# A change to a kernel

A Trainium2 kernel in raw Bass. Each change is traced through the code before it is run; then its result is given, and at the end why.

## The inputs

The reference program's inputs, by name, type and shape:

~~~text
L0_attn_x: float32 [2, 1024, 128]
L0_attn_W_q: float32 [128, 128]
L0_attn_W_k: float32 [128, 128]
L0_attn_W_v: float32 [128, 128]
L0_attn_W_o: float32 [128, 128]
L0_ffn_ln_gamma: float32 [128]
L0_ffn_ln_beta: float32 [128]
L0_ffn_fc1_q: int32 [128, 512]
L0_ffn_fc1_scales: float32 [1, 512]
L0_ffn_fc1_bias: float32 [512]
L0_ffn_fc2_q: int32 [512, 128]
L0_ffn_fc2_scales: float32 [4, 128]
L0_ffn_fc2_bias: float32 [128]
L1_attn_ln_gamma: float32 [128]
L1_attn_ln_beta: float32 [128]
L1_attn_Wq: float32 [128, 128]
L1_attn_bq: float32 [128]
L1_attn_Wk: float32 [128, 128]
L1_attn_bk: float32 [128]
L1_attn_Wv: float32 [128, 128]
L1_attn_bv: float32 [128]
L1_attn_Wo: float32 [128, 128]
L1_attn_bo: float32 [128]
L1_attn_mu: float32 [1, 1, 1, 1]
L1_ffn_w_gate: int32 [384, 128]
L1_ffn_w_up: int32 [384, 128]
L1_ffn_w_down: int32 [128, 384]
L2_attn_norm1_g: float32 [128]
L2_attn_norm1_b: float32 [128]
L2_attn_qkv_w: float32 [384, 128]
L2_attn_proj_w: float32 [128, 128]
L2_attn_proj_b: float32 [128]
L2_attn_norm2_g: float32 [128]
L2_attn_norm2_b: float32 [128]
L2_attn_fc1_w: float32 [512, 128]
L2_attn_fc1_b: float32 [512]
L2_attn_fc2_w: float32 [128, 512]
L2_attn_fc2_b: float32 [128]
L2_ffn_gate_w: float32 [16, 128]
L2_ffn_gate_bias: float32 [16]
L2_ffn_gate_proj: float32 [16, 176, 128]
L2_ffn_up_proj: float32 [16, 176, 128]
L2_ffn_down_proj: float32 [16, 128, 176]
L2_ffn_shared_gate_w: float32 [352, 128]
L2_ffn_shared_up_w: float32 [352, 128]
L2_ffn_shared_down_w: float32 [128, 352]
L3_attn_Wq: float32 [128, 128]
L3_attn_bq: float32 [128]
L3_attn_Wk: float32 [128, 128]
L3_attn_bk: float32 [128]
L3_attn_Wv: float32 [128, 128]
L3_attn_bv: float32 [128]
L3_attn_Wo: float32 [128, 128]
L3_attn_bo: float32 [128]
L3_ffn_Wr: float32 [128, 8]
L3_ffn_br: float32 [8]
L3_ffn_W1: float32 [8, 128, 512]
L3_ffn_b1: float32 [8, 512]
L3_ffn_W2: float32 [8, 512, 128]
L3_ffn_b2: float32 [8, 128]
~~~

## The kernel

This version passes the check below. Parts that the changes do not touch are left out, as marked.

~~~python
import concourse.bass as bass
from concourse import mybir
from contextlib import ExitStack
F32 = mybir.dt.float32
BF16 = mybir.dt.bfloat16
F32R = mybir.dt.float32r
I32 = mybir.dt.int32
ALU = mybir.AluOpType
ACT = mybir.ActivationFunctionType
AX = mybir.AxisListType
P = 128
D = 128
B = 2
S = 1024
TOK = B * S
NT = TOK // P
CH = 512
# ... lines 18 to 23 left out
KT = S // P
QH = S // CH
# ... lines 26 to 37 left out
E2, I2, NS2 = 16, 176, 2
R2 = 25
HID2 = E2 * I2
# ... lines 41 to 51 left out
def sandwich(nc, x, w, cols, rows, rope, fc1q, fc2q, s2row, l1int, l2fc, r2w, r2b, moe2,
             r3b, moe3a, moe3b, consts, out):
    ctx = ExitStack()
    with ctx:
        def sb(name, shape, dt=F32):
            return ctx.enter_context(nc.sbuf_tensor(name, shape, dt))
        def sem(name):
            return ctx.enter_context(nc.semaphore(name))
# ... lines 60 to 84 left out
        ident = sb("ident", [P, P])
# ... lines 86 to 96 left out
        PS = ctx.enter_context(nc.psum_tensor("PS", [P, 8 * CH], F32))
        def bank(i, a=0, b=CH):
            return PS[:, i * CH + a:i * CH + b]
        Yp = PS[:, 4 * CH:8 * CH]
# ... lines 101 to 138 left out
        wx = nc.dram_tensor("wx", (E2, TOK), F32, kind="Internal").ap()
# ... lines 140 to 145 left out
        v_own = sem("v_own")
# ... lines 147 to 208 left out
        def dve_y(dve, own, e, c):
            e.wait_y(dve, c)
            if e.add is not None:
                own.wait()
                own.link(dve.scalar_tensor_tensor(out=chunk(XH, c), in0=bank(e.y_at[c]), scalar=e.add,
                                                  in1=chunk(XH, c), op0=ALU.mult, op1=ALU.add))
            dve_stats(dve, own, STY, MVY[:, e.slot], e.y_tile, c).then_inc(y_var, 1)
# ... lines 216 to 244 left out
        def dve_edge(dve, own, e, before=lambda c: None):
            for s in range(NC + 1):
                if s < NC:
                    before(s)
                if e.norm_y and s < NC:
                    dve_y(dve, own, e, s)
# ... lines 251 to 291 left out
        def act_turned(act, e, c):
            act.wait_ge(xt_ready, e.n_x(c))
            src = bank(e.t_at[c])
            if e.split:
                act.activation(chunk(XH, c), src, ACT.Copy)
                ins = act.activation(chunk(hR, c), src, ACT.Copy)
            elif e.bias is None:
                ins = act.activation(chunk(hT, c), src, ACT.Copy)
# ... lines 300 to 315 left out
        def pe_turn_x(pe, e, c):
            pe.wait_ge(xn_ready, e.n_x(c))
            for t in tiles(c):
                ins = pe.transpose(bank(e.t_at[c], t % TPC * D, t % TPC * D + D), tile(XN, t), ident[:, :])
# ... lines 320 to 326 left out
        A = {}
# ... lines 328 to 332 left out
        sems(1, COMMON + "fill s_mm s_act mul pv ot ot_free")
# ... lines 334 to 362 left out
        def pe_values(pe, L, c, vbias):
            if vbias is not None:
                pe_bias(pe, bank(4 + c), vbias, D)
            for t in tiles(c):
                dst = PS[:, 4 * CH + t * D:4 * CH + (t + 1) * D]
# ... lines 368 to 370 left out
        def act_values(act, L, c):
# ... lines 372 to 374 left out
            act.activation(dst[:, c // QH, :, k0:k0 + TPC, :],
                           bank(4 + c).rearrange("p (k g e) -> p g k e", k=TPC, g=HG), ACT.Copy)\
# ... lines 377 to 436 left out
        def act_part0(act, L, c):
            src, dst = QKF[c % 2], qk_parts(c)
            for m in range(2):
                act.wait_ge(A[L, "qf"], 2 * c + m + 1)
                act.activation(dst[m][:, 0], src[m], ACT.Copy).then_inc(A[L, "part0"], 1)
        def act_part1(act, L, c):
            src, dst = QKF[c % 2], qk_parts(c)
            for m in range(2):
                act.wait_ge(A[L, "res"], 2 * c + m + 1)
                act.activation(dst[m][:, 1], src[m], ACT.Copy).then_inc(A[L, "part1"], 1)
# ... lines 447 to 494 left out
        def pe_turn_out(pe, L, c, at):
            for t in tiles(c):
                ins = pe.transpose(bank(at, t % TPC * D, t % TPC * D + D), tile(AT, t), ident[:, :])
# ... lines 498 to 502 left out
        def pe_y(pe, t, pairs, bias, at=4 * CH, ready=None):
            dst = PS[:, at + t * D:at + (t + 1) * D]
            if bias is not None and t % TPC == 0:
                pe_bias(pe, PS[:, at + t * D:at + t * D + CH], bias, D)
# ... lines 507 to 511 left out
        def act_attention_end(act, L, at):
            for c in (2, 3):
                act.wait_ge(A[L, "aT"], c + 1)
                act.activation(chunk(hT, c), bank(at[c - 2]), ACT.Copy).then_inc(A[L, "aTs"], 1)
# ... lines 516 to 542 left out
        def pe_max(pe, slots, m):
# ... lines 544 to 555 left out
            for x in range(2):
                r = slice(64 * x, 64 * x + ROWS)
                ins = pe.matmul(PS[:, slot(k, x):slot(k, x) + n], q[r, p, qt * P:qt * P + P],
                                key[r, p, hi * CH:hi * CH + n], start=True, stop=not diag)
            for half in range(2 if diag else 0):
                at = n - P + half * 64
                for x in range(2):
                    r = slice(64 * x, 64 * x + 64)
                    ins = pe.matmul(PS[:, slot(k, x) + at:slot(k, x) + at + 64], MASKQ[half][r, :], EYE64[r, :],
                                    start=False, stop=half == 1)
            ins.then_inc(A[0, "a_mm"], 1)
        def dve_max(dve, slots, m):
# ... lines 568 to 575 left out
            src = PS[:, slot(k, 0):slot(k, 0) + 2 * CH].rearrange("p (x n) -> p x n", x=2)[:, :, 0:max_cols(j)]
# ... lines 577 to 590 left out
        def pe_max_turn(pe, slots, g):
# ... lines 592 to 594 left out
            pe.transpose(PS[:, slot(k, 0):slot(k, 0) + CH].bitcast(BF16)[0:NROW, 0:P],
                         NB[g % 2][:, :, :].rearrange("p t n -> p (t n)"), identb[:, :]).then_inc(A[0, "a_mm"], 1)
        def dve_max_rows(dve, slots, g):
# ... lines 598 to 601 left out
            dve.tensor_copy(MT[:, :], PS[:, slot(k, 0):slot(k, 0) + CH].bitcast(BF16)[0:NROW, 0:P])\
# ... lines 603 to 640 left out
        def pe_weighted(pe, t, part):
# ... lines 642 to 655 left out
            for h in range(HG):
                ins = pe.matmul(PS[32 * h:32 * h + VC, 6 * CH + a:6 * CH + b], Vg[g % 2][:, kt, h, :],
# ... lines 658 to 660 left out
        def act_out0(act, n):
# ... lines 662 to 665 left out
            act.activation(OS[:, :], bank(6), ACT.Copy).then_inc(A[0, "o_sb"], 1)
        def pe_out0(pe, slots, n):
# ... lines 668 to 670 left out
            for i in range(TPC):
                ins = pe.transpose(PS[:, slot(k, 0) + i * P:slot(k, 0) + i * P + P], OS[:, i * P:i * P + P],
                                   ident[:, :])
            ins.then_inc(A[0, "a_mm"], 1)
        def dve_out0(dve, slots, n):
# ... lines 676 to 678 left out
            v = PS[:, slot(k, 0):slot(k, 0) + CH].rearrange("p (i h e) -> p i h e", i=TPC, h=HG)
# ... lines 680 to 705 left out
        def dve_beside_attend0(dve, own, g, s):
# ... lines 707 to 714 left out
            if g == 7 and s in (1, 2):
                dve_y(dve, own, e, s - 1)
# ... lines 717 to 843 left out
        def pe_weighted1(pe, hf, kt):
# ... lines 845 to 850 left out
            for h in range(HG):
                f = HG * kt + h
                ins = pe.matmul(PS[32 * h:32 * h + VC, 6 * CH:7 * CH], Vg[g % 2][:, kt, h, :],
                                EX[:, f * CH:f * CH + CH], start=kt == 0, stop=kt == KT - 1)
            ins.then_inc(A[1, "pv"], 1)
        def pe_out1(pe, hf):
# ... lines 857 to 859 left out
            for i in range(TPC):
                ins = pe.transpose(bank(7, i * P, i * P + P), OS[:, i * P:i * P + P], ident[:, :])
            ins.then_inc(A[1, "ot"], 1)
# ... lines 863 to 897 left out
        def dve_beside_gated(dve, own, hf):
# ... lines 899 to 902 left out
            if hf in (10, 11):
                dve_y(dve, own, edges[3], hf - 10)
# ... lines 905 to 912 left out
        def act_gated(act):
            act.wait_ge(mu_rows, 1)
            act.activation(EMU, col("mu"), ACT.Exp).then_inc(mu_rows, 1)
            for n in range(4 * NG):
                hf, qh, second = n // 2, n // 2 % 2, n % 2
                for j in range(NTILE):
# ... lines 919 to 933 left out
                    act.activation(dst, PS[:, (v % 2) * GRP * CH:((v % 2) * GRP + b - a) * CH],
# ... lines 935 to 953 left out
        def dve_gated(dve, own):
            dve.wait_ge(A[1, "part2"], 2 * NC)
            dve_quotient_begin(dve, own, 0)
            for hf in range(QH * NG):
# ... lines 958 to 971 left out
                if hf:
                    dve.wait_ge(A[1, "ot"], hf)
                dve.tensor_copy(OS[:, :], bank(6)).then_inc(A[1, "o_sb"], 1)
                dve.wait_ge(A[1, "ot"], hf + 1)
# ... lines 976 to 1034 left out
        R2W = arena(3328, E2)
        R2B = arena(3344, E2)
# ... lines 1037 to 1224 left out
        def pe_linear_turn(pe, c):
            pe.wait_ge(A[4, "o"], 2 * c + 2)
            for t in tiles(c):
                ins = pe.transpose(bank(c % 2, t % TPC * D, t % TPC * D + D), tile(XN, t), ident[:, :])
# ... lines 1229 to 1318 left out
        def act_linear(act, c):
            for i in range(3):
# ... lines 1321 to 1323 left out
                if i:
                    t = TPC * c + 2 * (i - 1)
                    act.activation(VF[:, t:t + 2, 0:D], pair_view(src, 1), ACT.Copy)
# ... lines 1327 to 1348 left out
        def act_linear_turned(act, c):
            act.wait_ge(A[4, "aT"], c + 1)
            act.activation(chunk(hT, c), bank(c % 2), ACT.Copy).then_inc(A[4, "aTs"], 1)
# ... lines 1352 to 1444 left out
        VGF = VG_ALL[:, :, :, :, :].rearrange("p a k h e -> p (a k h e)")
# ... lines 1446 to 1461 left out
        def act_lin_features(act, c, part):
# ... lines 1463 to 1474 left out
            act.activation(t1, src[:, :, 0:D], ACT.Exp)
            act.activation(t2, src[:, :, 0:D], ACT.Relu).then_inc(A[6, "exp"], 1)
            if c == 2 and part == 0:
                act.wait_ge(A[6, "kv"], 1)
            t = TPC * c % KT + 2 * part
            act.activation(VF6[:, t:t + 2, :], src[:, :, D:2 * D], ACT.Copy).then_inc(A[6, "vf"], 1)
        def dve_lin_features(dve, c, part):
            b = c % QH
            if part == 0:
                dve.wait_ge(A[6, "exp"], 3 * c + 1)
                if c == 2:
                    dve.wait_ge(A[7, "htl"], 2)
                dve.scalar_tensor_tensor(out=QF6[:, b * CH:b * CH + CH], in0=TA6[0], scalar=1.0, in1=TA6[1],
                                         op0=ALU.min, op1=ALU.add).then_inc(A[6, "feat"], 1)
            t1, t2 = [x[:, 0:256] for x in (TA6 if part else TB6)]
            at = b * CH + part * 256
            dve.wait_ge(A[6, "exp"], 3 * c + 2 + part)
            dve.scalar_tensor_tensor(out=KF6[:, at:at + 256], in0=t1, scalar=1.0, in1=t2,
                                     op0=ALU.min, op1=ALU.add).then_inc(A[6, "feat"], 1)
        def pe_lin_kv(pe, b):
            pe.wait_ge(A[6, "feat"], 6 * b + 6)
            pe.wait_ge(A[6, "vf"], 4 * b + 4)
            for k in range(KT):
                ins = pe.matmul(bank(7, 0, D), KF6[:, k * D:k * D + D], VF6[:, k, :], start=k == 0, stop=k == KT - 1)
            ins.then_inc(A[6, "kv"], 1)
        def dve_lin_kv(dve, b):
            dve.wait_ge(A[6, "kv"], b + 1)
            if b:
                dve.wait_ge(A[6, "aT"], QH * b)
            dve.tensor_tensor(KVB6, bank(7, 0, D), BLOCKM, ALU.mult).then_inc(A[6, "kvb"], 1)
        def pe_lin_out(pe, b):
            pe.wait_ge(A[6, "kvb"], b + 1)
            for c in range(QH * b, QH * b + QH):
                k = c % QH
                pe.matmul(bank(6 + k), KVB6, QF6[:, k * CH:k * CH + CH], start=True, stop=True)\
                  .then_inc(A[6, "aT"], 1)
        def pe_lin_proj(pe, b):
            for c in range(QH * b, QH * b + QH):
                pe.wait_ge(A[6, "aTs"], c + 1)
                for t in tiles(c):
                    pe_y(pe, t, [(tile(hT, t), W[:, WM["o3"], :])], RW["bo3"], at=(6 + c % QH - c) * CH)
        def act_lin_out(act, b):
            for c in range(QH * b, QH * b + QH):
                act.wait_ge(A[6, "aT"], c + 1)
                act.activation(chunk(hT, c), bank(6 + c % QH), ACT.Copy).then_inc(A[6, "aTs"], 1)
        def dve_top_k(dve, own, vals, e, k, sel, best, tmp, nt=NT):
            a, b, c = tmp
            for t in range(nt):
                ins = dve.max(best[:, t, :], vals[:, t, :])
            own.link(ins)
            kth = best[:, :, k - 1:k].broadcast_to([P, nt, e])
            dve.tensor_tensor(sel, vals, kth, ALU.is_gt)
            own.link(dve.tensor_tensor(a, vals, kth, ALU.is_equal))
            own.mark(dve.tensor_reduce(out=best[:, :, 7:8], in_=sel, axis=AX.X, op=ALU.add))
        def dve_top_k_ties(dve, own, vals, e, k, sel, best, tmp, nt=NT):
            a, b, c = tmp
            own.wait()
            own.link(dve.tensor_scalar(best[:, :, 7:8], best[:, :, 7:8], -1.0, float(k), ALU.mult, ALU.add))
            src, dst, n = a, b, 1
            while n < e:
                dve.tensor_copy(dst[:, :, 0:n], src[:, :, 0:n])
                own.link(dve.tensor_tensor(dst[:, :, n:e], src[:, :, n:e], src[:, :, 0:e - n], ALU.add))
                src, dst = dst, (c if dst is b else b)
                n *= 2
            own.link(dve.tensor_tensor(dst, src, best[:, :, 7:8].broadcast_to([P, nt, e]), ALU.is_le))
            own.link(dve.tensor_tensor(dst, dst, a, ALU.mult))
            own.link(dve.tensor_tensor(sel, sel, dst, ALU.add))
        def dve_bf16_parts(dve, own, src, dst, rest, e):
            own.link(dve.tensor_copy(dst[:, :, 0, 0:e], src))
            own.link(dve.tensor_tensor(rest, src, dst[:, :, 0, 0:e], ALU.subtract))
            own.link(dve.tensor_copy(dst[:, :, 1, 0:e], rest))
            return dve.tensor_tensor(dst[:, :, 2, 0:e], rest, dst[:, :, 1, 0:e], ALU.subtract)
        def grid(at, e):
            return work(at, NT * e).rearrange("p (t e) -> p t e", e=e)
        for n in (5, 7):
            for nm in ("lg", "sc", "sc2", "cw", "cwT", "cwTs") if n == 7 else ("lg", "sc", "cw", "cwT", "cwTs", "wx"):
                A[n, nm] = sem(f"S{n}_{nm}")
        CW5 = work(7168, NT * E2).rearrange("p (t e) -> p t e", e=E2)
        WT5 = VGF[0:E2, 0:S]
        WT7 = work(7680, CH)[0:QH * E3]
        CW7 = [work(7424 + KT * E3 * b, KT * E3).rearrange("p (k h e) -> p k h e", h=QH, e=E3) for b in range(B)]
        SC5 = grid(5120, E2)
        LG5 = (2, 6)
        def pe_logits(pe, c):
            pe.wait_ge(h_ready, edges[5].n_x(c))
            for t in tiles(c):
                at = t % KT * E2
                ins = pe.matmul(bank(LG5[c // QH], at, at + E2), tile(XH, t), R2W, start=True, stop=True)
            ins.then_inc(A[5, "lg"], 1)
        def act_scores5(act, b):
            act.wait_ge(A[5, "lg"], QH * b + QH)
            act.activation(SC5[:, b * KT:b * KT + KT].rearrange("p t e -> p (t e)"),
                           bank(LG5[b], 0, KT * E2), ACT.Sigmoid).then_inc(A[5, "sc"], 1)
        def pe_turn_weights5(pe, b):
            pe.wait_ge(A[5, "cw"], b + 1)
            for k in range(KT):
                ins = pe.transpose(PS[0:E2, 6 * CH + k * P:6 * CH + k * P + P], CW5[:, b * KT + k], ident[:, :])
            ins.then_inc(A[5, "cwT"], 1)
        def act_turn_weights5(act, b):
            act.wait_ge(A[5, "cwT"], b + 1)
            if b:
                act.wait_ge(A[5, "wx"], 16 * b)
            act.activation(WT5, PS[0:E2, 6 * CH:8 * CH], ACT.Copy).then_inc(A[5, "cwTs"], 1)
        def owners(r):
            k = ORDER5[r]
            cuts = [(e, max(k * P, e * I2), min(k * P + P, e * I2 + I2)) for e in range(E2)]
            return [(e, slice(a - k * P, z - k * P)) for e, a, z in cuts if a < z]
        def sp_weights_out5(sp, b):
            sp.wait_ge(A[5, "cwTs"], b + 1)
            sp.dma_start(wx[:, b * S:b * S + S], WT5).then_inc(A[5, "wx"], 16)
            sp.wait_ge(A[5, "wx"], 16 * (b + 1))
        def sp_weights5(sp, c, r):
            n = weighted(R2 * c + r)
            slot = n % len(WB5)
            if n >= len(WB5):
                k, j = divmod(n - len(WB5), R2 - SHARED5)
                sp.wait_ge(A[5, "p"], R2 * k + SHARED5 + j + 1)
            for e, part in owners(r):
                sp.dma_start(WB5[slot][part], wx[e:e + 1, c * CH:c * CH + CH].broadcast_to([part.stop - part.start, CH]))\
                  .then_inc(w5_in[slot], 16)
        def weights_landed5(c, r):
            n = weighted(R2 * c + r)
            done = [(k, j) for k in range(NC) for j in range(SHARED5, R2)][0:n + 1]
            return n % len(WB5), 16 * sum(len(owners(j)) for m, (k, j) in enumerate(done) if m % len(WB5) == n % len(WB5))
        def dve_clear5(dve, own):
            own.mark(dve.memset(SCAN5, 1.0))
            own.wait()
            own.link(dve.memset(SCAN5[:, :, 0:1], 0.0))
        SCAN5 = work(6528, KT * E2).rearrange("p (t e) -> p t e", e=E2)
        SF5, SEL5, TMP5, U5 = [grid(5376 + 128 * i, E2)[:, 0:KT] for i in range(4)]
        G5 = [work(5888 + 32 * i, KT * 4).rearrange("p (t g) -> p t g", g=4) for i in range(6)]
        CMP5 = [work(6080 + 128 * i, KT * 16).rearrange("p (t g k) -> p t g k", g=4, k=4) for i in range(2)]
        BEST5 = work(6336, KT * 8).rearrange("p (t e) -> p t e", e=8)
        ONE5 = work(6400, KT * E2).rearrange("p (t e) -> p t e", e=E2)
        def dve_route5_a(dve, own, b):
            top1, top2, low, best, gs, gr = G5
            pair = CMP5[0].rearrange("p t g k -> p (t g k)")
            hi, lo = [pair[:, 64 * i:64 * i + 64].rearrange("p (n j) -> p n j", j=2) for i in range(2)]
            flat = [x.rearrange("p t g -> p (t g)") for x in G5]
            dve.wait_ge(A[5, "sc"], b + 1)
            own.link(dve.tensor_tensor(SF5, SC5[:, b * KT:b * KT + KT],
                                       R2B.unsqueeze(1).broadcast_to([P, KT, E2]), ALU.add))
            v = SF5.rearrange("p t (g j) -> p (t g) j", j=4)
            dve.tensor_tensor(hi, v[:, :, 0:2], v[:, :, 2:4], ALU.max)
            own.link(dve.tensor_tensor(lo, v[:, :, 0:2], v[:, :, 2:4], ALU.min))
            dve.tensor_tensor(flat[0], hi[:, :, 0], hi[:, :, 1], ALU.max)
            dve.tensor_tensor(flat[1], hi[:, :, 0], hi[:, :, 1], ALU.min)
            own.link(dve.tensor_tensor(flat[2], lo[:, :, 0], lo[:, :, 1], ALU.max))
            own.link(dve.tensor_tensor(best, top2, low, ALU.max))
            own.link(dve.tensor_tensor(gs, top1, best, ALU.add))
        def dve_route5_b(dve, own, b):
            gs, gr = G5[4], G5[5]
            other = gs.unsqueeze(2).broadcast_to([P, KT, 4, 4])
            mine = gs.unsqueeze(3).broadcast_to([P, KT, 4, 4])
            more, same = CMP5
            dve.tensor_tensor(more, other, mine, ALU.is_gt)
            own.link(dve.tensor_tensor(same, other, mine, ALU.is_equal))
            for g in range(1, 4):
                ins = dve.tensor_tensor(more[:, :, g, 0:g], more[:, :, g, 0:g], same[:, :, g, 0:g], ALU.add)
            own.link(ins)
            own.link(dve.tensor_reduce(out=gr, in_=more, axis=AX.X, op=ALU.add))
            own.link(dve.tensor_scalar(gr, gr, 1.5, None, ALU.is_lt))
            own.link(dve.tensor_tensor(TMP5.rearrange("p t (g j) -> p (t g) j", j=4),
                                       SF5.rearrange("p t (g j) -> p (t g) j", j=4),
                                       gr.rearrange("p t g -> p (t g)").unsqueeze(2).broadcast_to([P, KT * 4, 4]),
                                       ALU.mult))
            for t in range(KT):
                ins = dve.max(BEST5[:, t, :], TMP5[:, t, :])
            own.mark(ins)
        def dve_route5_c(dve, own, b):
            own.wait()
            kth = BEST5[:, :, 3:4].broadcast_to([P, KT, E2])
            dve.tensor_tensor(SEL5, TMP5, kth, ALU.is_gt)
            own.link(dve.tensor_tensor(U5, TMP5, kth, ALU.is_equal))
            dve.tensor_tensor_scan(ONE5.rearrange("p t e -> p (t e)"), SCAN5.rearrange("p t e -> p (t e)"),
                                   U5.rearrange("p t e -> p (t e)"), 0.0, ALU.mult, ALU.add)
            own.link(dve.tensor_reduce(out=BEST5[:, :, 7:8], in_=SEL5, axis=AX.X, op=ALU.add))
            own.link(dve.tensor_scalar(BEST5[:, :, 7:8], BEST5[:, :, 7:8], -1.0, 4.0, ALU.mult, ALU.add))
            own.link(dve.tensor_tensor(ONE5, ONE5, BEST5[:, :, 7:8].broadcast_to([P, KT, E2]), ALU.is_le))
            own.link(dve.tensor_tensor(U5, U5, ONE5, ALU.mult))
            own.link(dve.tensor_tensor(SEL5, SEL5, U5, ALU.add))
            own.mark(dve.tensor_tensor(SEL5, SEL5, SC5[:, b * KT:b * KT + KT], ALU.mult))
        def dve_route5_d(dve, own, b):
            own.wait()
            own.link(dve.tensor_reduce(out=BEST5[:, :, 0:1], in_=SEL5, axis=AX.X, op=ALU.add))
            own.link(dve.tensor_scalar(BEST5[:, :, 0:1], BEST5[:, :, 0:1], 1e-20, None, ALU.add))
            own.link(dve.reciprocal(BEST5[:, :, 1:2], BEST5[:, :, 0:1]))
            dve.tensor_tensor(CW5[:, b * KT:b * KT + KT], SEL5, BEST5[:, :, 1:2].broadcast_to([P, KT, E2]), ALU.mult)\
               .then_inc(A[5, "cw"], 1)
        for nm in ("htl", "w", "w_own", "gm", "um", "sg", "t", "p", "hi", "h", "dm", "ot"):
            A[5, nm] = sem(f"S5_{nm}")
        LAG5 = 3
        HL5 = [work_rounded(512 * i, 512) for i in range(LAG5)]
        HD5 = [work_rounded(1536 + 512 * i, 512) for i in range(LAG5)]
        OT5 = work(3072, TOK)
        spare = KS_ALL[:, :, :, :].rearrange("p a b n -> p (a b n)").bitcast(F32)
        PR5 = [spare[:, CH * i:CH * i + CH] for i in range(2)]
        SG5 = [spare[:, CH * (2 + i):CH * (3 + i)] for i in range(2)]
        for nm in ("htl", "w", "w_own"):
            A[7, nm] = sem(f"S7_{nm}")
        def pool_split_weights(pool, stage, n, raw, hi, rest):
            pool.tensor_copy(hi, raw).then_inc(A[stage, "w_own"], 1)
            pool.wait_ge(A[stage, "w_own"], n + 1)
            pool.tensor_tensor(rest, raw, hi.bitcast(F32), ALU.subtract).then_inc(A[stage, "w"], 1)
        RP = 5
        ORDER5 = [22, 23, 24] + list(range(22))
        SHARED5 = 3
        SPLITS5 = [("g", 4), ("u", 4), ("d", 4), ("g", 0), ("u", 0), ("d", 0), ("g", 1), ("u", 1), ("d", 1),
                   ("g", 2), ("u", 2), ("d", 2), ("g", 3), ("u", 3), ("d", 3)]
        W5 = {piece: n for n, piece in enumerate(SPLITS5)}
        def weighted(i):
            c, r = divmod(i, R2)
            return (R2 - SHARED5) * c + max(0, r - SHARED5)
        def pool_split5(pool, m, k):
            raw, hi, rest = dict(g=(MG, MGH, MGL), u=(MU, MUH, MUL), d=(MD, MDH, MDL))[m]
            at = slice(k * RP * P, (k + 1) * RP * P)
            pool_split_weights(pool, 5, W5[m, k], raw[:, at], hi[:, at], rest[:, at])
        def pe_split5(pe, c, r, names):
            k = ORDER5[r] // RP
            if c == 0 and (r == 0 or ORDER5[r - 1] // RP != k):
                pe.wait_ge(A[5, "w"], max(W5[m, k] for m in names) + 1)
        def pool_rest_of_h(pool, n, c):
            pool.wait_ge(h_ready, edges[n].n_x(c))
            pool.tensor_tensor(chunk(HTL[n], c), chunk(XH, c), chunk(hR, c).bitcast(F32), ALU.subtract)\
                .then_inc(A[n, "htl"], 1)
        def pe_parts(pe, dst, w, x, start, stop):
            pe.matmul(dst, w[0], x[0], start=start, stop=False)
            pe.matmul(dst, w[0], x[1], start=False, stop=False)
            return pe.matmul(dst, w[1], x[0], start=False, stop=stop)
        def pe_hidden_parts(pe, dst, w, x, start, stop, rest_ready, n):
            pe.matmul(dst, w[0], x[0], start=start, stop=False)
            pe.matmul(dst, w[1], x[0], start=False, stop=False)
            pe.wait_ge(rest_ready, n)
            return pe.matmul(dst, w[0], x[1], start=False, stop=stop)
        def pe_turn_y(pe, e, c, src, ready, n):
            pe.wait_ge(ready, n)
            for t in tiles(c):
                ins = pe.transpose(bank(e.y_at[c], t % TPC * D, t % TPC * D + D), tile(src, t), ident[:, :])
            ins.then_inc(y_ready, 1)
        N5 = R2 * NC
        def pe_moe5(pe):
            def down(i):
                c, r = divmod(i, R2)
                pe.wait_ge(A[5, "hi"], i + 1)
                pe_split5(pe, c, r, "d")
                if r == 0 and c:
                    pe.wait_ge(A[5, "ot"], c)
                k = slice(ORDER5[r] * D, ORDER5[r] * D + D)
                pe_hidden_parts(pe, bank(5), (MDH[:, k], MDL[:, k]), (HD5[i % LAG5], HL5[i % LAG5]),
                                r == 0, r == R2 - 1, A[5, "h"], i + 1).then_inc(A[5, "dm"], 1)
            for i in range(N5):
                c, r = divmod(i, R2)
                x = (chunk(hR, c), chunk(HTL[5], c))
                k = slice(ORDER5[r] * P, ORDER5[r] * P + P)
                if r == 0:
                    pe.wait_ge(A[5, "htl"], c + 1)
                pe_split5(pe, c, r, "gu")
                if i >= 2:
                    pe.wait_ge(A[5, "sg"], i - 1)
                pe_parts(pe, bank(i % 2), (MGH[:, k], MGL[:, k]), x, True, True).then_inc(A[5, "gm"], 1)
                if i == 0:
                    pe.wait_ge(A[5, "sc"], 1)
                elif i >= 3:
                    pe.wait_ge(A[5, "p"], i - 2)
                pe_parts(pe, bank(2 + i % 3), (MUH[:, k], MUL[:, k]), x, True, True).then_inc(A[5, "um"], 1)
                if i >= LAG5:
                    down(i - LAG5)
                pe_beside_moe5(pe, c, r)
            for i in range(N5 - LAG5, N5):
                down(i)
        def pe_beside_moe5(pe, c, r):
            if c == 0 and r == 2:
                pe_turn_weights5(pe, 0)
            if c == 0 and r == 5:
                pe.wait_ge(A[5, "cwTs"], 1)
                pe_turn_x(pe, edges[5], 2)
            if c == 0 and r == 6:
                pe_turn_x(pe, edges[5], 3)
            if c == 0 and r == 9:
                pe.wait_ge(h_ready, edges[5].n_x(3))
                pe_logits(pe, 2)
            if c == 0 and r == 10:
                pe_logits(pe, 3)
            if c == 1 and r == 1:
                pe_turn_weights5(pe, 1)
            if c and r == (11 if c == 3 else 4):
                if c == 1:
                    pe.wait_ge(A[5, "cwTs"], 2)
                if c == 3:
                    pe.wait_ge(A[7, "lgs"], 2)
                elif c == 2:
                    pe.wait_ge(A[6, "vf"], 2)
                pe_turn_y(pe, edges[6], c - 1, OT5, A[5, "ot"], c)
            if c and r == (20 if c == 3 else 11):
                pe_turn_x(pe, edges[6], c - 1)
            if c in (1, 2) and r == 13:
                pe_lin_features(pe, c - 1, 0)
            if c in (1, 2) and r == 17:
                pe_lin_features(pe, c - 1, 1)
            if c == 2 and r == 20:
                pe_lin_kv(pe, 0)
            if c == 2 and r == 22:
                pe_lin_out(pe, 0)
            if c == 3 and r == 0:
                pe_lin_proj(pe, 0)
            if c == 3 and r == 7:
                pe_turn_x(pe, edges[7], 0)
            if c == 3 and r == 8:
                pe_turn_x(pe, edges[7], 1)
            if c == 3 and r == 9:
                pe_logits7(pe, 0)
            if c == 3 and r == 10:
                pe_logits7(pe, 1)
            if c == 3 and r == 21:
                pe_turn_weights7(pe, 0)
        def act_moe5(act):
            def upper(i):
                act.wait_ge(A[5, "p"], i + 1)
                if i >= LAG5:
                    act.wait_ge(A[5, "dm"], i - LAG5 + 1)
                act.activation(HD5[i % LAG5], PR5[i % 2], ACT.Copy).then_inc(A[5, "hi"], 1)
            def out(c):
                act.wait_ge(A[5, "dm"], R2 * c + R2)
                act.activation(chunk(OT5, c), bank(5), ACT.Copy).then_inc(A[5, "ot"], 1)
            for i in range(N5):
                c, r = divmod(i, R2)
                act.wait_ge(A[5, "gm"], i + 1)
                if i >= 2 and (i - 2) % R2 < SHARED5:
                    act.wait_ge(A[5, "p"], i - 1)
                elif i >= 2:
                    act.wait_ge(A[5, "t"], weighted(i - 1))
                act.activation(SG5[i % 2], bank(i % 2), ACT.Silu).then_inc(A[5, "sg"], 1)
                if i:
                    upper(i - 1)
                if c and r == 2:
                    out(c - 1)
                act_beside_moe5(act, c, r)
# ... lines 1812 to 1818 stand in the diff
            if c == 0 and r == 4:
                act_apply(act, edges[5], 3)
            if c == 0 and r == 7:
                act_turned(act, edges[5], 2)
            if c == 0 and r == 8:
                act_turned(act, edges[5], 3)
            if c == 0 and r == 11:
                act_scores5(act, 1)
            if c == 1 and r == 1:
                act_turn_weights5(act, 1)
            if c and r == (21 if c == 3 else 12):
                act_turned(act, edges[6], c - 1)
            if c in (1, 2) and r == 14:
                act_lin_features(act, c - 1, 0)
            if c in (1, 2) and r == 18:
                act_lin_features(act, c - 1, 1)
            if c == 2 and r == 23:
                act_lin_out(act, 0)
            if c == 3 and r == 8:
                act_turned(act, edges[7], 0)
            if c == 3 and r == 9:
                act_turned(act, edges[7], 1)
            if c == 3 and r == 13:
                act_route7(act, 0, 0)
            if c == 3 and r == 16:
                act_route7(act, 0, 1)
            if c == 3 and r == 22:
                act_turn_weights7(act, 0)
        def dve_moe5(dve, own):
            def rest(i):
                dve.wait_ge(A[5, "hi"], i + 1)
                dve.tensor_tensor(HL5[i % LAG5], PR5[i % 2], HD5[i % LAG5].bitcast(F32), ALU.subtract)\
                   .then_inc(A[5, "h"], 1)
            for i in range(N5):
                c, r = divmod(i, R2)
                dve.wait_ge(A[5, "sg"], i + 1)
                gate = SG5[i % 2]
                if r >= SHARED5:
                    slot, landed = weights_landed5(c, r)
                    gate = WB5[slot]
                    dve.wait_ge(w5_in[slot], landed)
                    dve.tensor_tensor(gate, SG5[i % 2], gate, ALU.mult).then_inc(A[5, "t"], 1)
                if i:
                    rest(i - 1)
                if r >= SHARED5:
                    dve.wait_ge(A[5, "t"], weighted(i + 1))
                if i >= 2:
                    dve.wait_ge(A[5, "h"], i - 1)
                dve.wait_ge(A[5, "um"], i + 1)
                dve.tensor_tensor(PR5[i % 2], gate, bank(2 + i % 3), ALU.mult).then_inc(A[5, "p"], 1)
                dve_beside_moe5(dve, own, c, r)
            rest(N5 - 1)
        def dve_beside_moe5(dve, own, c, r):
            if c == 0 and r == 0:
                dve_x(dve, own, edges[5], 2)
            if c == 0 and r == 1:
                dve_x(dve, own, edges[5], 3)
            if c == 0 and r == 12:
                dve_route5_a(dve, own, 1)
            if c == 0 and r == 15:
                dve_route5_b(dve, own, 1)
            if c == 0 and r == 18:
                dve_route5_c(dve, own, 1)
            if c == 0 and r == 21:
                dve_route5_d(dve, own, 1)
            if c and r == (12 if c == 3 else 5):
                dve_y(dve, own, edges[6], c - 1)
            if c and r == (14 if c == 3 else 6):
                dve_x(dve, own, edges[6], c - 1)
            if c in (1, 2) and r == 15:
                dve_lin_features(dve, c - 1, 0)
            if c in (1, 2) and r == 18:
                dve_lin_features(dve, c - 1, 1)
            if c == 2 and r == 20:
                dve_lin_kv(dve, 0)
            if c == 3 and r == 0:
                dve_y(dve, own, edges[7], 0)
            if c == 3 and r == 1:
                dve_y(dve, own, edges[7], 1)
            if c == 3 and r == 2:
# ... lines 1899 to 2006 left out
        def pe_turn_weights7(pe, b):
            pe.wait_ge(A[7, "cw"], b + 1)
            for k in range(TPC):
                ins = pe.transpose(bank(6, k * P, k * P + P)[0:QH * E3], CW7[b][:, k].rearrange("p h e -> p (h e)"),
                                   ident[:, :])
            ins.then_inc(A[7, "cwT"], 1)
        def act_turn_weights7(act, b):
# ... lines 2014 to 2016 left out
            act.activation(WT7, bank(6)[0:QH * E3], ACT.Copy).then_inc(A[7, "cwTs"], 1)
        def sp_weights_out7(sp, b):
            sp.wait_ge(A[7, "cwTs"], b + 1)
# ... lines 2020 to 2033 left out
        def pe_moe7(pe):
            pe.wait_ge(A[7, "cwTs"], 1)
            pe_turn_y(pe, edges[6], 3, OT5, A[5, "ot"], NC)
# ... lines 2037 to 2064 left out
        def pe_beside_moe7(pe, c, m):
# ... lines 2066 to 2091 left out
            if c == 2 and m == 14:
                pe.wait_ge(A[7, "cwTs"], 2)
# ... lines 2094 to 2099 left out
        def act_moe7(act):
            for i in range(N7 + 5):
# ... lines 2102 to 2107 left out
                if 1 <= i < N7 + 1:
# ... lines 2109 to 2112 left out
                    act.activation(HG7[n % RING7], GE7[n % RING7], ACT.Copy).then_inc(A[7, "hi"], 1)
# ... lines 2114 to 2144 left out
        def dve_moe7(dve, own):
            dve_y(dve, own, edges[6], 3)
# ... lines 2147 to 2182 left out
        def dve_end(dve, own, c):
            dve_y(dve, own, edges["end"], c)
            dve_x(dve, own, edges["end"], c)
            dve_shift(dve, own, c)
        def dve_beside_moe7(dve, own, c, m):
# ... lines 2188 to 2197 left out
            if c == 1 and m == 1:
                dve_y(dve, own, edges[7], 2)
                dve_y(dve, own, edges[7], 3)
# ... lines 2201 to 2215 left out
            if c == 2 and m == 16:
                dve_y(dve, own, edges["end"], 0)
# ... lines 2218 to 2220 left out
            if c == 2 and m == 20:
                dve_y(dve, own, edges["end"], 1)
# ... lines 2223 to 2225 left out
            if c == 3 and m == 16:
                dve_y(dve, own, edges["end"], 2)
# ... lines 2228 to 2233 left out
                 3: Edge(3, 2, y_ready, y_at=(7, 7, 6, 7), t_at=(7, 7, 0, 1), pool_apply=(0, 1)),
                 4: Edge(4, 3, y_ready, eps2=1, keep=True, scale=col("g2a"), bias=col("b2a")),
                 "4b": Edge("4b", None, A[4, "pj"], inner=True, scale=col("g2b"), bias=col("b2b")),
                 5: Edge(5, 4, y_ready, t_at=(0, 1, 6, 7), add=1.0, split=True),
                 6: Edge(6, 5, y_ready, y_at=(6, 6, 6, 6), t_at=(7, 7, 7, 7), pool_apply=range(NC)),
                 7: Edge(7, 6, y_ready, y_at=(6, 7, 6, 7), t_at=(6, 7, 6, 7), split=True, pool_apply=range(NC)),
                 "end": Edge("end", 7, y_ready, y_at=(6, 7, 6, 7), turn=False)}
        def turned(n):
            return edges[n].n_x(NC - 1)
        NBASE = 3
        block = ctx.enter_context(nc.Block())
        def dve_first_between(dve, own):
            e1, e2 = edges[1], edges[2]
            dve_y(dve, own, e1, 2)
            dve_y(dve, own, e1, 3)
            dve_x(dve, own, e1, 2)
            dve_x(dve, own, e1, 3)
            dve_y(dve, own, e2, 0)
            dve_y(dve, own, e2, 1)
            dve_x(dve, own, e2, 0)
            dve_x(dve, own, e2, 1)
            dve_keep(dve, own, e1, 2)
            dve_keep(dve, own, e1, 3)
            dve_y(dve, own, e2, 2)
            dve_y(dve, own, e2, 3)
            dve_x(dve, own, e2, 2)
            dve_x(dve, own, e2, 3)
            for c in range(QH):
                rest_of_part0(dve, 1, c)
            for c in range(QH):
                part2(dve, 1, c)
            for c in range(QH, NC):
                dve_part0(dve, 1, c)
                rest_of_part0(dve, 1, c)
                dve_part1(dve, 1, c)
                part2(dve, 1, c)
        def dve_between(dve, own):
            e3, e4, e4b, e5 = edges[3], edges[4], edges["4b"], edges[5]
            dve_y(dve, own, e3, 2)
            dve_y(dve, own, e3, 3)
            dve_glu(dve, 0)
            dve_x(dve, own, e3, 2)
            dve_x(dve, own, e3, 3)
            dve_glu(dve, 1)
            dve.memset(VF[:, :, D:D + 1], 1.0)
            dve_y(dve, own, e4, 0)
            dve_y(dve, own, e4, 1)
            dve_x(dve, own, e4, 0)
            dve_glu(dve, 2)
            dve_x(dve, own, e4, 1)
            dve_glu(dve, 3)
            late(dve, 1)
            dve_y(dve, own, e4, 2)
            dve_y(dve, own, e4, 3)
            dve_linear(dve, own, 0)
            dve_x(dve, own, e4, 2)
            dve_linear(dve, own, 1)
            dve_x(dve, own, e4, 3)
            dve_keep(dve, own, e4, 0)
            dve_kv_blocks(dve, 0)
            dve_keep(dve, own, e4, 1)
            dve_linear_norm(dve, own, 0)
            dve_linear_norm(dve, own, 1)
            dve_linear(dve, own, 2)
            dve_linear(dve, own, 3)
            dve_kv_blocks(dve, 1)
            dve_x(dve, own, e4b, 0)
            dve_x(dve, own, e4b, 1)
            dve_linear_norm(dve, own, 2)
            dve_linear_norm(dve, own, 3)
            dve_keep(dve, own, e4, 2)
            dve_keep(dve, own, e4, 3)
            dve_clear5(dve, own)
            dve_x(dve, own, e4b, 2)
            dve_y(dve, own, e5, 0)
            dve_x(dve, own, e4b, 3)
            dve_y(dve, own, e5, 1)
            dve_x(dve, own, e5, 0)
            dve_x(dve, own, e5, 1)
            late(dve, 2)
# ... lines 2314 to 2322 stand in the diff
                pool_y(pw, e1, first)
                pool_y(pw, e1, first + 1)
                pool_x(pw, e1, first)
                pool_x(pw, e1, first + 1)
                pool_keep(pw, first)
                pool_keep(pw, first + 1)
            for first in (0, 2):
                pool_y(pw, e2, first)
                pool_y(pw, e2, first + 1)
                pool_x(pw, e2, first)
                pool_x(pw, e2, first + 1)
        def pool_between(pool, pw):
            e3, e4, e4b, e5 = edges[3], edges[4], edges["4b"], edges[5]
            pieces = iter(SPLITS5)
            def splits(count):
                for _ in range(count):
                    pool_split5(pool, *next(pieces))
            pool_y(pw, e3, 2)
            pool_y(pw, e3, 3)
            pool_x(pw, e3, 2)
            pool_x(pw, e3, 3)
            pool_y(pw, e4, 0)
            pool_y(pw, e4, 1)
            pool_x(pw, e4, 0)
            pool_x(pw, e4, 1)
            pool_keep(pw, 0)
            pool_keep(pw, 1)
            pool_y(pw, e4, 2)
            pool_y(pw, e4, 3)
            pool_x(pw, e4, 2)
            pool_x(pw, e4, 3)
            pool_keep(pw, 2)
            pool_keep(pw, 3)
            late(pool, 2)
            splits(4)
            pool_x(pw, e4b, 0)
            pool_x(pw, e4b, 1)
            splits(5)
            pool_x(pw, e4b, 2)
            pool_y(pw, e5, 0)
            pool_x(pw, e4b, 3)
            pool_y(pw, e5, 1)
            pool_x(pw, e5, 0)
            pool_x(pw, e5, 1)
            splits(2)
            pool_rest_of_h(pool, 5, 0)
            pool_y(pw, e5, 2)
            pool_y(pw, e5, 3)
            pool.wait_ge(A[5, "cw"], 1)
            pool_x(pw, e5, 2)
            pool_x(pw, e5, 3)
            splits(4)
        @block.sync
        def _(sp):
            xv = x.rearrange("b (k p) d -> p (b k) d", p=P)
            Xv = X[:, :].rearrange("p (t d) -> p t d", d=D)
            for c in range(NC):
                k = slice(c * TPC, c * TPC + TPC)
                sp.dma_start(Xv[:, k], xv[:, k]).then_inc(x_in[c], 16)
            sp.dma_start(W[:, :, :], w).then_inc(w_in, 16)
            sp.dma_start(C[:, :], cols).then_inc(c_in, 16)
            sp.dma_start(RWS, rows).then_inc(c_in, 16)
            sp.dma_start(masks[:, :], consts.bitcast(BF16)).then_inc(c_in, 16)
            sp.dma_start(COS, rope[0]).then_inc(rope_in, 16)
            sp.dma_start(SIN, rope[1]).then_inc(rope_in, 16)
            for dst, src in ((FQ1, fc1q), (FQ2, fc2q), (FS2, s2row)):
                sp.dma_start(dst, src).then_inc(f0_in, 16)
            sp_attend0(sp)
            sp_gated(sp)
            sp_late(sp)
            outv = out.rearrange("b (k p) d -> p (b k) d", p=P)
            for c in range(NC):
                k = slice(c * TPC, c * TPC + TPC)
                sp.wait_ge(x_done, c + 1)
                sp.dma_start(outv[:, k], Xv[:, k]).then_inc(out_done, 16)
            sp.wait_ge(out_done, 16 * NC)
        @block.gpsimd
        def _(pool):
            pool.memset(ident[:, :], 0.0).then_inc(p_own, 1)
            pool.memset(identb[:, :], 0.0).then_inc(p_own, 1)
# ... lines 2403 to 2406 left out
            for m in (ident, identb):
# ... lines 2408 to 2483 left out
def layout(inputs):
# ... lines 2485 to 2528 left out
    r2w = np.concatenate([T(f["L2_ffn_gate_w"]), np.broadcast_to(f["L2_ffn_gate_bias"][None], (P, E2)),
# ... lines 2530 to 2566 left out
~~~

## The check

Each version is built for the chip and then run in the instruction-level simulator with its race detector on. The run must end, and the outputs must be finite and agree with the reference within bounds. A version can fail by a data race, a semaphore race, a deadlock, NaN or inf, wrong values, a read of memory that it has not written, or a refusal by the build. The simulator fills memory that was never written with NaN and refuses most reads of bytes that still belong to an earlier tile.

## Change 1, to the kernel above

~~~diff
--- before.py
+++ after.py
@@ -1812,7 +1812,7 @@
             upper(N5 - 1)
             out(NC - 1)
         def act_beside_moe5(act, c, r):
-            if c == 0 and r == 2:
+            if c == 0 and r == 0:
                 act_turn_weights5(act, 0)
             if c == 0 and r == 3:
                 act_apply(act, edges[5], 2)
@@ -2314,9 +2314,9 @@
             dve_y(dve, own, e5, 2)
             dve_route5_a(dve, own, 0)
             dve_route5_b(dve, own, 0)
-            dve_y(dve, own, e5, 3)
             dve_route5_c(dve, own, 0)
             dve_route5_d(dve, own, 0)
+            dve_y(dve, own, e5, 3)
         def pool_first_between(pw):
             e1, e2 = edges[1], edges[2]
             for first in (0, 2):
~~~

### Trace

1. Hunk 1, `act_beside_moe5`: `act_turn_weights5(act, 0)` moves from `c == 0 and r == 2` to `r == 0`. It touches semaphores cwT and cwTs, the ACT read of PSUM banks 6 and 7 on E2 = 16 partitions, and the write of WT5.
 Hunk 2, `dve_between`: `dve_y(dve, own, e5, 3)` moves from between `dve_route5_b` and `dve_route5_c` to after `dve_route5_d`. It touches the PSUM bank of Y chunk 3, XH chunk 3, y_var, the own semaphore, and the position of the cw increment.

2. Hunk 1: can ACT block for ever at i = 0? ACT waits gm >= 1, runs Silu, raises sg to 1, then blocks on `act.wait_ge(A[5, "cwT"], 1)`. PE must reach `pe_turn_weights5(pe, 0)`, called at i = 2.
 PE i = 0: htl >= 1, w >= 2 (ORDER5[0] = 22, k = 4, pieces g4 and u4), gate matmul to bank 0, sc >= 1, up matmul to bank 2.
 PE i = 1: no sg wait; banks 1 and 3.
 PE i = 2: `wait_ge(A[5, "sg"], i - 1)` is sg >= 1, already raised. The up matmul goes to bank 4; the p wait starts only at i = 3. `down` also starts at i = 3.
 So PE reaches the transposes with one Silu done. They wait cw >= 1, which DVE raises in `dve_route5_d`, before its moe loop and after sc, which PE has seen too. No cycle appears.

3. Later trips: after cwTs = 1, ACT resumes at i = 1 with gm already 2 or more. `upper(0)` needs p >= 1 from DVE, which needs sg 1 and um 1. DVE at i = 0 and 1 uses no weight row (r < SHARED5 = 3). SP's WT5 output waits cwTs >= 1. The b = 0 copy has no wx wait in either place. The move on ACT closes.

4. Hunk 2: what does `dve_y(e5, 3)` read? `in0=bank(e.y_at[c])`, as `e.add` is 1.0. Edge 5 is `Edge(5, 4, y_ready, t_at=(0, 1, 6, 7), add=1.0, split=True)`, without y_at, so the default applies; its defining line is left out. `Yp = PS[:, 4 * CH:8 * CH]` and `pe_y`'s default `at=4 * CH` with `at + t * D` put tiles 12 to 15 at columns 3584 to 4095, bank 7. Chunk 2 is in bank 6, chunk 3 in bank 7.

5. What does PE write after cw? `PS[0:E2, 6 * CH + k * P:6 * CH + k * P + P]` for k = 0 to 7: k = 0 to 3 fill bank 6, and k = 4 to 7 fill bank 7, partitions 0 to 15. Before, both `dve_y(e5, 2)` and `dve_y(e5, 3)` preceded the DVE chain whose last instruction raises cw, so `pe.wait_ge(A[5, "cw"], b + 1)` also covered DVE's last read of bank 7.
 Now that increment is issued before the bank 7 read. For k = 4 the first write covers columns 0 to 127 of bank 7, which DVE reads on partitions 0 to 15.

6. Does another wait order that read before the transposes? PE's waits in `pe_moe5` up to there are htl >= 1, w >= 2, sc >= 1, sg >= 1 and cw >= 1. The htl increment for chunk 0 is `pool_rest_of_h(pool, 5, 0)`, issued before `pool_y(pw, e5, 3)`, so Pool has not yet met the y_var of chunk 3. The w pieces come earlier still. sc is needed by `dve_route5_a`, earlier than the moved call. sg >= 1 follows ACT's first Silu, which waits gm only; the printed ACT uses of edge 5 chunks 2 and 3 are `act_apply` at r = 3 and 4. The first p wait is at i = 3. No printed wait contains the new `dve_y(e5, 3)`.

7. Can the moved call itself stall? Its Y chunk comes from stage 4, and its y_var increment feeds Pool, which reaches `pool.wait_ge(A[5, "cw"], 1)` after `pool_y(pw, e5, 3)`. cw is already raised by then, so Pool proceeds. `dve_route5_c` still begins with `own.wait()` after the mark in `dve_route5_b`.

8. The access is a TensorE write against a VectorE read in bank 7, partitions 0 to 31. The Trainium skill's PSUM page says hardware does not arbitrate two engines on one bank and quadrant: it raises a collision, and readers mostly get wrong data. Wrong XH values could also follow if the transposes win, but the unordered pair comes first.

9. Weighing: the ACT move holds through sg = 1. The DVE move takes the read of bank 7 out from under cw, on which PE relies before writing that bank. The forecast is a data race on bank 7 between `dve_y(e5, 3)` and `pe_turn_weights5(pe, 0)`. The doubt left is an unseen ACT wait ahead of the first Silu.

Verdict before the run: it fails with a data race (chance of passing: 5 in 100).

### Result

The version failed with a data race.

~~~text
PsumBankConflict: PSUM bank conflict (core 0): PE WRITE(PS) and the earlier DVE READ(PS) both use PSUM bank 7, partitions 0-31, and nothing orders them: the earlier instruction is DVE instruction #1210 and engine PE is only synchronized with DVE instructions through #1209.
Prior Instruction I-16148 : DVE TensorScalarPtr wait:S[v_own]>=152 out=[dt.float32@XH_set+1536:[[2048, 128], [1, 512]]] in=[dt.float32@PS_set+3584:[[4096, 128], [1, 512]], 1, dt.float32@XH_set+1536:[[2048, 128], [1, 512]]] op0=AluOpType.mult reverse0=False op1=AluOpType.add reverse1=False apply_transpose=False is_tensor_scalar_addr=False is_scalar_tensor_tensor=True is_tensor_tensor_scan=False negate_second_output=False  update:S[v_own]++1
Current Instruction I-7391 :  PE Matmult out=[dt.float32@PS_set+3584:[[4096, 16], [1, 128]]] in=[dt.float32@ident_set:[[128, 128], [1, 128]], dt.float32@SHARED_set+30784:[[34816, 128], [1, 16]]] start_tensor_calc=True stop_tensor_calc=True is_transpose=True tile_size=(128, 32) tile_position=(0, 0) 
~~~

## Trying a fix

Steps 5 and 6 found this. PE's `PS_set+3584`, 16 partitions by 128 columns, is the k = 4 transpose; DVE #1210, the bank 7 read, trails #1209, PE's last synchronized instruction. The read must precede cw again, so `dve_y` goes between `dve_route5_c` and `dve_route5_d`.

~~~diff
--- before.py
+++ after.py
@@ -2316,6 +2316,6 @@
             dve_route5_b(dve, own, 0)
             dve_route5_c(dve, own, 0)
+            dve_y(dve, own, e5, 3)
             dve_route5_d(dve, own, 0)
-            dve_y(dve, own, e5, 3)
         def pool_first_between(pw):
             e1, e2 = edges[1], edges[2]
~~~

The bank 7 read again comes before the cw increment, while `dve_route5_c` stays ahead of it and the ACT move remains. `dve_route5_d` starts with `own.wait()`, as `dve_route5_c` did in the old place. SEL5 must now survive `dve_y`, whose statistics tile likely lies elsewhere. The ACT turn at r == 0 needs only PE's i = 2, which sg = 1 permits. A left-out ACT wait is the remaining risk. Chance of passing: 91 in 100.

The patched version passed the check.

The run confirms that the race on bank 7 is gone and that the kernel passes with the ACT move kept; the patched version was not run on a chip. The patch cures the fault. It gives up half of hunk 2: cw again waits behind `dve_y(e5, 3)`. "The read must precede cw again" is too strong: a further PE wait covering the read would also order it. "needs only PE's i = 2" omits cw >= 1. Where `STY` and `MVY` lie is left out, so that SEL5 survives `dve_y` rests on the passing run and not on the printed code.

## Why change 1 failed

The deciding rule, that two engines may not use one 32-partition quadrant of a PSUM bank unordered (here partitions 0-31 of bank 7), is in the message and the Trainium skill's PSUM page. Before the change, `dve_y(e5, 3)` stood ahead of `dve_route5_c`, so cw covered its read; the change put the read behind that increment, and nothing else that PE waits for covers it. That page says hardware does not arbitrate and that colliding readers mostly get wrong data, so on a chip the values that DVE reads could be wrong if the two overlap.

The trace in hindsight. Steps 5 and 6 decided it, and the message confirms the pair.

Step 6 is false where it says "the printed ACT uses of edge 5 chunks 2 and 3 are `act_apply` at r = 3 and 4": `act_turned` at r = 7 and 8 is printed too. Both come after the transposes at r = 2, so the finding stands.

Step 4 rested on a left-out default for `y_at`; the message settles bank 7. Step 9's doubt about an unseen ACT wait is settled by the message: PE had passed its sg wait and was still synchronized with DVE only through #1209, so no wait behind sg covers the read. The ACT move, kept in the patched version, finished there, as steps 2 and 3 argued.

To carry over. When an access to PSUM is moved past the increment of a semaphore on its own engine, check which other engine reads or writes the same bank and quadrant after waiting for that semaphore, and whether any further wait there covers the moved access.
